# A change to a kernel

A Trainium2 kernel in Tile. Each change is traced through the code before it is run; then its result is given, and at the end why.

## The inputs

The reference program's inputs, by name, type and shape:

~~~text
x: float32 [8, 128, 36, 36]
L0_conv_c0: float32 [1, 128, 1, 1]
L0_conv_w_x: float32 [128, 128, 1, 1]
L0_conv_b_x: float32 [128]
L0_conv_w_qx: float32 [128, 128, 3, 3]
L0_conv_w_qc: float32 [128, 128, 3, 3]
L0_conv_w_kx: float32 [128, 128, 3, 3]
L0_conv_w_kc: float32 [128, 128, 3, 3]
L0_conv_w_vx: float32 [128, 128, 3, 3]
L0_conv_w_vc: float32 [128, 128, 3, 3]
L0_conv_w_z: float32 [128, 256, 1, 1]
L0_conv_b_z: float32 [128]
L0_conv_w_n: float32 [128, 256, 1, 1]
L0_conv_b_n: float32 [128]
L0_conv_w_h: float32 [128, 384, 1, 1]
L0_conv_b_h: float32 [128]
L0_conv_w_o: float32 [128, 128, 1, 1]
L0_conv_b_o: float32 [128]
L1_attn_mask: bool [4, 512]
L1_attn_Wq: float32 [128, 128]
L1_attn_bq: float32 [128]
L1_attn_Wk: float32 [128, 128]
L1_attn_bk: float32 [128]
L1_attn_w: float32 [128]
L1_attn_bw: float32 [1]
L1_ffn_gate_w: float32 [64, 128]
L1_ffn_gate_b: float32 [64]
L1_ffn_weight1: float32 [64, 129, 512]
L1_ffn_weight2: float32 [64, 513, 128]
~~~

## The kernel

This version passes the check below. Parts that the changes do not touch are left out, as marked.

~~~python
# ... lines 1 to 5 stand in the diff
from concourse.masks import make_identity
from concourse._compat import with_exitstack
F32 = mybir.dt.float32
AF = mybir.ActivationFunctionType
ALU = mybir.AluOpType
AX = mybir.AxisListType
NB, C, H, W = 8, 128, 36, 36
N = H * W
HV, WV = H - 2, W - 2
HW = W // 2
D = HV * WV
CH = 432
NCH = N // CH
RC = H // NCH
T = 108
NT = N // T
TPC = CH // T
KT = [(j, min(128, N - j)) for j in range(0, N, 128)]
NKT = len(KT)
REM = KT[-1][1]
DT = 116
DTILES = [(o, min(DT, D - o)) for o in range(0, D, DT)]
# ... lines 28 to 30 left out
E, HID, O = 64, 512, 128
NHC = HID // 128
EG = 4
NGR = E // EG
NF = 8
FIVES = 4 * 5 * (NF // 2)
SLOTS = []
for m in range(NF // 2):
    for i in range(2):
        half = (m + i) % 2
        SLOTS.append((m, [slice(64 * half + 32 * h, 64 * half + 32 * h + 32) for h in range(2)]))
# ... lines 42 to 54 stand in the diff
    tc: tile.TileContext,
    x: bass.AP,
    c0: bass.AP,
    w_x: bass.AP,
    b_x: bass.AP,
    w_q: bass.AP,
    w_k: bass.AP,
# ... lines 62 to 80 left out
):
    nc = tc.nc
    mm = nc.tensor.matmul
    ctx.enter_context(tc.manual_schedule())
    const = ctx.enter_context(tc.tile_pool(name="const", bufs=1))
    small = ctx.enter_context(tc.tile_pool(name="small", bufs=3))
    dram = ctx.enter_context(
        tc.tile_pool(name="dram", bufs=1, space=bass.MemoryType.DRAM)
    )
    def loaded(ap, name, pool=const, tag=None):
# ... lines 91 to 97 stand in the diff
    pooled = const.tile([128, E, NB], F32, tag="pooled", name="pooled")
    ident = const.tile([128, 128], F32, tag="ident", name="ident")
    make_identity(nc, ident)
    eod = dram.tile([NB, E, O], F32, tag="eod", name="eod")
    with ExitStack() as loop, ExitStack() as score:
        def pool(name, bufs, stack=loop, side="left", space=bass.MemoryType.SB):
            return stack.enter_context(
                tc.tile_pool(name=name, bufs=bufs, side=side, space=space)
# ... lines 106 to 112 stand in the diff
        kstp = pool("kstp", 3, score, "right")
        qfp = pool("qfp", NF + 1, score, "right")
        lp = pool("lp", 3, score, "right")
        rpp = pool("rpp", 3, score, "right")
        acc = pool("acc", 2, score, "right")
        ps_d = pool("ps_d", 2, score, "right", bass.MemoryType.PSUM)
        ps_n = pool("ps_n", 4, space=bass.MemoryType.PSUM)
        def big_tile(name):
            return big.tile([128, NT * 128], F32, tag="big", name=name)
        def chunk_tile(name):
            return chunks.tile([128, CH], F32, tag="chunk", name=name)
        def aux(name):
            return ps_n.tile([128, 512], F32, tag="n", name=name)
        xs = {}
# ... lines 127 to 147 stand in the diff
        nc.gpsimd.memset(ones, 1.0)
        gavg = const.tile([C, C], F32, tag="gavg", name="gavg")
        gavg3 = gavg.rearrange("p (g r) -> p g r", r=C // G)
        nc.gpsimd.memset(gavg, G / C)
        nc.gpsimd.affine_select(
            out=gavg3, in_=gavg3, compare_op=ALU.is_ge, fill=0.0, base=0,
            pattern=[[-(C // G), G], [0, C // G]], channel_multiplier=1,
        )
        nc.gpsimd.affine_select(
# ... lines 157 to 178 stand in the diff
            ve = small.tile(shape, F32, tag="ve", name="ve")
            nc.vector.tensor_scalar(ve, var, eps, None, ALU.add)
            return ve
        def rsqrt(dst, ve):
# ... lines 183 to 188 stand in the diff
            return (True, rest)
        behind = [0]
        def bmm(out, lhsT, rhs, **kw):
            behind[0] += max(out.free_size(), 128) + 20
            mm(out, lhsT, rhs, **kw)
        def turned_to(out, in_, identity):
            behind[0] += 148
            nc.tensor.transpose(out, in_, identity)
        def conv_turns(taps, rows, y0, dst, inner):
# ... lines 198 to 200 left out
            for j in range(4):
# ... lines 202 to 207 left out
                ps = ps.rearrange("p (a b) -> p a b", b=HW)
                for (t0, cols), used in ((even, j < 3), (odd, j > 0)):
                    if used:
                        d = dst[:, :, cols]
                        m = ps[:, :, t0 : t0 + d.shape[-1]]
                        if j == 0 or (j == 1 and cols is odd[1]):
                            nc.vector.tensor_copy(d, m)
                        elif j == 2 and cols is odd[1]:
                            nc.vector.tensor_sub(d, d, m)
# ... lines 217 to 248 stand in the diff
                nc.vector.bn_stats(st[:, c, :], r[:, c * CH : (c + 1) * CH])
                yield step()
            mv = small.tile([C, 2], F32, tag="gn_mv", name="gn_mv")
            nc.vector.bn_aggr(mv, st)
            yield matmuls(1)
            pm = aux("pm")
            bmm(pm[:, :1], gavg, mv[:, 0:1], start=True, stop=True)
            yield TAKE
            gm = small.tile([C, 1], F32, tag="gm", name="gm")
            nc.vector.tensor_copy(gm, pm[:, :1])
            dev = small.tile([C, 1], F32, tag="dev", name="dev")
            nc.vector.tensor_sub(dev, mv[:, 0:1], gm)
            nc.vector.scalar_tensor_tensor(dev, dev, dev, mv[:, 1:2], ALU.mult, ALU.add)
            yield matmuls(1)
            pv = aux("pgv")
# ... lines 264 to 269 stand in the diff
            wxn = chunk_tile("wxn")[:, :C]
            nc.gpsimd.tensor_scalar(wxn, wx_s, rs, None, ALU.mult)
            yield matmuls(3)
            pb = aux("pb")
            bmm(pb[:, :1], wxn, gm, start=True, stop=True)
            yield TAKE
# ... lines 276 to 278 left out
            for c in range(NCH):
# ... lines 280 to 292 left out
                yield step()
                eng.tensor_sub(u[:, 2], e1, o0)
                eng.tensor_sub(u[:, 3], o1, o0)
                yield matmuls(1)
        convolved = {}
        def grid(t, width):
# ... lines 299 to 304 stand in the diff
                )
        def layer0(b):
            r = xs[b][:, :N]
# ... lines 308 to 316 stand in the diff
                    wv_t, (r0, nr), 1, grid(v[:, r0 * WV : (r0 + nr) * WV], WV), True
                )
            yield matmuls(1)
            vw = big_tile("vw")[:DT, : NDT * C].rearrange("p (j c) -> p j c", c=C)
            for g in range(0, NDT, 4):
                some = DTILES[g : g + 4]
                tp = aux("pvw")
# ... lines 324 to 339 left out
                q = chunk_tile("q0")
# ... lines 341 to 404 left out
        def signs():
            sign = big_tile("sign")[:, : NF * 128]
            nc.gpsimd.memset(sign, 0.0)
            for n, first, half in ((5, 0, sign[:, : NF * 64]), (6, FIVES, sign[:, NF * 64 :])):
                groups = NF * 64 >> n
                for r in range(n):
                    v = half.rearrange("p (g h b l) -> p g h b l", g=groups, b=2, l=2**r)
                    for bit, value in ((0, -1.0), (1, 1.0)):
                        w = v[:, :, :, bit, :]
                        nc.gpsimd.affine_select(
                            out=w, in_=w, compare_op=ALU.not_equal, fill=value, base=-first - r,
                            pattern=[[-n, groups], [0, 2 ** (n - 1 - r)], [0, 2**r]],
# ... lines 417 to 445 stand in the diff
            nc.vector.tensor_copy(cs_s, pcs2[:, :, 0])
            nc.vector.tensor_scalar(fb_s, pcs2[:, :, 1], -SHIFT, None, ALU.add)
# ... lines 448 to 459 stand in the diff
            st = small.tile([128, NKT, 6], F32, tag="ln_st", name="ln_st")
            mv = small.tile([128, NKT, 2], F32, tag="ln_mv", name="ln_mv")
            nc.gpsimd.memset(mv, 1.0)
            yield matmuls(2)
            for g in range(0, NKT, 4):
                tp = aux("tpl")
                some = list(range(g, min(g + 4, NKT)))
# ... lines 467 to 481 left out
            full = N // 128
            nc.sync.dma_start(
                tokd[b][: full * 128].rearrange("(t p) c -> p t c", p=128), tok[:, :full, :]
            )
            o, n = KT[-1]
            nc.sync.dma_start(tokd[b][o : o + n], tok[:n, NKT - 1, :])
# ... lines 488 to 494 stand in the diff
            rs = small.tile([128, NKT], F32, tag="ln_rs", name="ln_rs")
# ... lines 496 to 516 stand in the diff
                tp = aux("tpc")
                some = list(range(g, min(g + 4, NKT)))
                for t in some:
                    o, n = KT[t]
                    turned_to(
                        tp[:, (t - g) * 128 : (t - g) * 128 + n], xh[:n, t, :C], ident[:n, :n]
                    )
                yield TAKE
                lo, hi = KT[g][0], KT[some[-1]][0] + KT[some[-1]][1]
                nc.vector.tensor_copy(xT[:, lo:hi], tp[:, : hi - lo])
                yield matmuls()
            xr = two.tile([128, C + 1], F32, tag="xr", name="xr")
# ... lines 529 to 555 stand in the diff
            bmm(pq[:, :CH], a_q[:, q * 128 : (q + 1) * 128], xT[:, c * CH : (c + 1) * CH],
               start=True, stop=True)
            yield TAKE
            nc.scalar.activation(qf[:, 0, :], pq[:, :CH], AF.Exp, bias=fb_s[:, q : q + 1])
            nc.gpsimd.tensor_scalar(
                qf[:, 1, :], qf[:, 0, :], cs_s[:, q : q + 1], None, ALU.mult
# ... lines 562 to 568 stand in the diff
                t2 = big_tile("t2").rearrange("p (t c) -> p t c", c=128)
                mv = two.tile([T, NT, 2], F32, tag="t2_mv", name="t2_mv")
                attended[b] = (t2, mv)
            t2, mv = attended[b]
# ... lines 573 to 603 stand in the diff
                    t2[:T, at, :], pa[:, :C], inv, t2[:T, at, :], ALU.mult, ALU.add
                )
# ... lines 606 to 622 stand in the diff
        def gate_logits(b, chunks):
            t2, mv = attended[b]
            if b not in logits:
                logits[b] = (
                    big_tile("probs")[:E, :N],
                    small.tile([E, NCH], F32, tag="mx", name="mx"),
                )
            pr, mx = logits[b]
# ... lines 631 to 637 left out
            def turned(c, name):
                tp = aux("tp2")
                for j in range(TPC):
                    turned_to(tp[:, j * T : (j + 1) * T], t2[:T, c * TPC + j, :], ident[:T, :T])
                return tp, chunk_tile(name)
            for c in chunks:
                tp, tt = turned(c, "t2T")
# ... lines 645 to 663 stand in the diff
                nc.vector.tensor_copy(xc, tp[:, :CH])
                yield matmuls(2)
                pg = aux("pg")
                bmm(pg[:E, :CH], gw_s, xc, start=True, stop=True)
                yield TAKE
# ... lines 669 to 673 left out
        def gate_tokens(b):
            t2, _ = attended.pop(b)
            pr, mx = logits.pop(b)
            nm = small.tile([E, 1], F32, tag="nm", name="nm")
            yield step()
            nc.vector.tensor_reduce(nm, mx, AX.X, ALU.max, negate=True)
            yield step(2)
            tot = small.tile([E, 1], F32, tag="tot", name="tot")
            nc.scalar.activation(pr, pr, AF.Exp, bias=nm, accum_out=tot)
            yield step(2)
# ... lines 684 to 691 stand in the diff
            gt = big_tile("gt")[:E, :N]
            nc.vector.match_replace(out=gt, in_to_replace=top, in_values=pr, imm_value=0.0)
            yield step(2)
            (nc.vector if b == NB - 1 else nc.gpsimd).tensor_sub(gt, pr, gt)
            nc.sync.dma_start(gd[b], gt)
            yield matmuls(3)
            half = NT // 2
# ... lines 699 to 719 left out
        def drain(*gens):
            for g in gens:
                for _ in g:
                    pass
        order = list(range(NKT - 1))
        order.insert(5, NKT - 1)
        units = [(b, c, j) for b in range(NB) for c in range(NCH) for j in order]
        slots = []
# ... lines 728 to 743 stand in the diff
            qf = qfp.tile([128, 2, CH], F32, tag="qf", name="qf")
            qf_of[b, c, q] = qf
            return query_block(b, c, q, qf)
        def products(u, k, part, outs):
            b, c, j = units[u]
            kf = kf_of[u]
            if j < NKT - 1:
                q, rows = SLOTS[k]
                for h in range(2):
# ... lines 753 to 781 stand in the diff
            u, k = slots[p]
            lq = lq_of[u, k // 2]
            o = 2 * (k % 2)
            mult = nc.vector.tensor_mul
            rem = units[u][2] == NKT - 1
            if k in DVE_PAIRS and not rem:
                if k == DVE_PAIRS[0]:
                    live["d"] = acc.tile([128, CH], F32, tag="accd", name="accd")
                    mult(live["d"], ns[0], lq[:, o, :])
                    mult(ns[1], ns[1], lq[:, o + 1, :])
                    nc.vector.tensor_add(live["d"], ns[1], live["d"])
                else:
                    for h in range(2):
                        mult(ns[h], ns[h], lq[:, o + h, :])
                    for h in range(2):
# ... lines 797 to 836 stand in the diff
                says = next(self[0], None)
                if says is None:
                    self.popleft()
                self.wants_matmuls, rest = says or (True, 0)
                self.ready = p + rest
            def due(self, p, wants_matmuls):
# ... lines 843 to 876 stand in the diff
            rem = j == NKT - 1
            if k == 0:
                prefetch(u + 2)
                if c == 0 and j == 1:
                    if b > 0:
# ... lines 882 to 891 stand in the diff
            if pending and pending[0][0] <= p:
                exps(p, *pending.popleft()[1:])
            last = p + 1 == len(slots) or slots[p + 1][0] != u
            if j == order[-1] and u + 1 < len(units) and k % 3:
                used = IN_TURN.index(SLOTS[k][0]) + 1
                if used < NF:
# ... lines 898 to 909 stand in the diff
            tc.tile_pool(name="wts", bufs=4, side="right", reuse_waits="tile")
        )
        hidp = ctx.enter_context(tc.tile_pool(name="hidp", bufs=2, side="right"))
        biases = ctx.enter_context(tc.tile_pool(name="biases", bufs=1, side="right"))
        ps_last = ctx.enter_context(
            tc.tile_pool(name="ps_last", bufs=4, side="right", space=bass.MemoryType.PSUM)
        )
        def load_experts(g):
            es = slice(g * EG, (g + 1) * EG)
            w1 = wts.tile([128, EG, HID], F32, tag="w1", name="w1")
            nc.sync.dma_start(w1, weight1[es, :128, :].rearrange("e d h -> d e h"))
            w2 = wts.tile([128, EG, NHC * O], F32, tag="w2", name="w2")
            nc.sync.dma_start(
                w2, weight2[es, :HID, :].rearrange("e (p c) o -> p e (c o)", c=NHC)
            )
# ... lines 925 to 932 stand in the diff
        pooled_s = biases.tile([128, E, 32], F32, tag="pooled_s", name="pooled_s")
        nc.gpsimd.memset(pooled_s, 0.0)
        nc.gpsimd.tensor_copy(pooled_s[:, :, : NB - 1], pooled[:, :, : NB - 1])
        drain(*urgent)
        drain(gate_tokens(NB - 1))
    last = ctx.enter_context(tc.tile_pool(name="last", bufs=1))
    def aux(name):
        return ps_last.tile([128, 512], F32, tag="aux", name=name)
    nc.vector.tensor_copy(pooled_s[:, :, NB - 1], pooled[:, :, NB - 1])
    gates, res = [], []
    for b in range(NB):
        if b % 2 == 0:
            gates.append(last.tile([128, N], F32, tag=f"gates{b}", name="gates"))
        nc.sync.dma_start(gates[b // 2][E * (b % 2) : E * (b % 2) + E], gd[b])
        res.append(big_tile("res")[:, :N])
        nc.sync.dma_start(res[b], t2d[b])
    out_s = last.tile([128, NGR, O], F32, tag="out_s", name="out_s")
    hidden, hidden_t, sums_of = {}, {}, {}
    def inner(g):
        ph = aux("phid")
# ... lines 953 to 961 stand in the diff
    def turned(g):
        x = hidden.pop(g)
        pt = aux("phT")
        for c in range(NHC):
            nc.tensor.transpose(pt[:, c * 128 : (c + 1) * 128], x[:, c::NHC], ident)
# ... lines 967 to 997 left out
        eos.append(last.tile([128, O], F32, tag=f"eo{h}", name="eo"))
# ... lines 999 to 1012 left out
def kernel(**inputs):
# ... lines 1014 to 1025 left out
    weight1, weight2 = a["L1_ffn_weight1"], a["L1_ffn_weight2"]
# ... lines 1027 to 1031 left out
        "w_q": taps(conv["w_qx"]),
        "w_k": taps(conv["w_kx"]),
        "w_v": taps(conv["w_vx"]),
        "w_vc": taps(conv["w_vc"]),
# ... lines 1036 to 1054 left out
    for name, v in laid.items():
        v = _np.ascontiguousarray(v)
        arrays[f"in_{name}_dram"] = v
        args.append(
            nc.dram_tensor(
# ... lines 1060 to 1062 left out
    args.append(nc.dram_tensor("out_0_dram", (NB, C, N), F32, kind="ExternalOutput").ap())
# ... lines 1064 to 1067 left out
~~~

## The check

Each version is built for the chip and then run in the instruction-level simulator with its race detector on. The run must end, and the outputs must be finite and agree with the reference within bounds. A version can fail by a data race, a semaphore race, a deadlock, NaN or inf, wrong values, a read of memory that it has not written, or a refusal by the build. The simulator fills memory that was never written with NaN and refuses most reads of bytes that still belong to an earlier tile. Tile gives a tile its slot at its first write; tiles of one tag take their slots in the order in which the code first writes them, while other ready work may be reordered; a deadlock over slots is found when the kernel is built. The race detector takes semaphore waits and drains, with what follows from them, as order. Queue order serves between TensorE's matmuls and transposes, except in the row-tile case below; on another engine it does not order a compute instruction's write after an earlier compute instruction's read, whatever the distance. It also counts as data races, when nothing orders them, two engines on one PSUM bank and 32-partition quadrant, reads included; two matmuls from different row tiles of one tiling mode into one bank and quadrant; and two Pool instructions in which different Q7 cores both read or both write the same 16 partitions, the cores being counted from each operand's start partition. A wait on an engine's compute instruction covers its earlier compute instructions. Most reads of SBUF or PSUM bytes last written under another tensor's name are refused, padding included.

## Change 1, to the kernel above

~~~diff
--- before.py
+++ after.py
@@ -1,5 +1,6 @@
 from collections import deque
 from contextlib import ExitStack
+from itertools import chain
 import concourse.bass as bass
 import concourse.tile as tile
 from concourse import mybir
@@ -42,13 +43,14 @@
     SLOTS.append((NF // 2 + m, [slice(64 * h, 64 * h + 64) for h in range(2)]))
 NP = len(SLOTS)
 IN_TURN = [m + i for m in range(NF // 2) for i in (0, NF // 2)]
-FIRST = 6
-NES = 9
 LAG = 3
 SHIFT = 6.5
 DVE_PAIRS = (2, 5, 8, 11)
-PACE = 350
-REM_SLOTS = [([q + m for m in range(NF // 2)], rows) for q, rows in SLOTS[:3]]
+PACE = 400
+HALVES = [slice(0, 64), slice(64, 128)]
+REM_BANKS = [[(q + i, rows) for i in range(2) for rows in HALVES] for q in (0, 2)]
+REM_BANKS.append([(NF // 2 + i, slice(0, 128)) for i in range(4)])
+REM_SLOTS = [REM_BANKS[:2], REM_BANKS[2:]]
 @with_exitstack
 def kernel_body(
     ctx: ExitStack,
@@ -91,7 +93,8 @@
         t = pool.tile(list(ap.shape), F32, tag=tag or name, name=name)
         nc.sync.dma_start(t, ap)
         return t
-    kd = [dram.tile([NKT, 128, NF * 128], F32, tag=f"kd{b % 2}", name=f"kd{b}") for b in range(NB)]
+    kd = [dram.tile([128, NF, N], F32, tag=f"kd{b % 2}", name=f"kd{b}") for b in range(NB)]
+    krd = [dram.tile([128, NF, 2 * REM], F32, tag=f"krd{b % 2}", name=f"krd{b}") for b in range(NB)]
     tokd = [dram.tile([N, C], F32, tag=f"tokd{b % 2}", name=f"tokd{b}") for b in range(NB)]
     t2d = [dram.tile([C, N], F32, tag=f"t2d{b}", name=f"t2d{b}") for b in range(NB)]
     gd = [dram.tile([E, N], F32, tag=f"gd{b}", name=f"gd{b}") for b in range(NB)]
@@ -106,7 +109,7 @@
             )
         big = pool("big", 8, ctx)
         chunks = pool("chunks", 8)
-        etp = pool("etp", NES)
+        etp = pool("etp", NKT + 1)
         one = pool("one", 1)
         two = pool("two", 2)
         kfp = pool("kfp", 3, score, "right")
@@ -127,21 +130,34 @@
         def load_x(b):
             xs[b] = big_tile(f"x{b}")
             nc.sync.dma_start(xs[b][:, :N], x[b])
+        raw_taps, turned_taps = {}, {}
+        def load_raw_taps(w, name):
+            h = big_tile(name)[:, : 12 * C].rearrange("p (y j c) -> p y j c", y=3, j=4)
+            g = w.rearrange("i (y x) o -> i y x o", x=3)
+            g1 = chunk_tile("g1")[:, : 3 * C].rearrange("p (y c) -> p y c", y=3)
+            nc.sync.dma_start(h[:, :, 0, :], g[:, :, 0, :])
+            nc.sync.dma_start(h[:, :, 3, :], g[:, :, 2, :])
+            nc.sync.dma_start(g1, g[:, :, 1, :])
+            raw_taps[name] = (h, g1)
         load_x(0)
         wx_s = loaded(w_x, "w_x")
         bx_s = loaded(b_x, "b_x")
+        load_raw_taps(w_k, "wk_t")
+        w_in = [loaded(w, "w_in", chunks, "chunk") for w in (wq1, wk1)]
+        load_raw_taps(w_v, "wv_t")
+        load_raw_taps(w_q, "wq_t")
         wh_s = loaded(w_h, "w_h")
         bh_s = loaded(b_h, "b_h")
         wo_s = loaded(w_o, "w_o")
         bo_s = loaded(b_o, "b_o")
         c0_s = loaded(c0, "c0")
-        gw_s = loaded(gate_w, "gate_w")
-        gb_s = loaded(gate_b, "gate_b")
         w1_s = loaded(w1v, "w1v")
         bq_s = loaded(bq1, "bq1")
         bk_s = loaded(bk1, "bk1")
         bw_s = const.tile([128, 1], F32, tag="bw", name="bw_s")
         nc.sync.dma_start(bw_s, bw.to_broadcast([128, 1]))
+        gw_s = loaded(gate_w, "gate_w")
+        gb_s = loaded(gate_b, "gate_b")
         neg_half = const.tile([128, NT], F32, tag="neg_half", name="neg_half")
         nc.gpsimd.memset(neg_half, -0.5)
         ones = const.tile([128, 128], F32, tag="ones", name="ones")
@@ -157,22 +173,38 @@
             out=gavg3, in_=gavg3, compare_op=ALU.is_ge, fill=0.0, base=C // G - 1,
             pattern=[[C // G, G], [0, C // G]], channel_multiplier=-1,
         )
+        pairs = const.tile([128, 2, 2], F32, tag="pairs", name="pairs")
+        nc.gpsimd.memset(pairs, 0.0)
+        for s in range(2):
+            nc.gpsimd.memset(pairs[64 * s : 64 * s + 64, 1, s : s + 1], 1.0)
+            for o in (32 * s, 64 + 32 * s):
+                nc.gpsimd.memset(pairs[o : o + 32, 0, s : s + 1], 1.0)
+        by_key = const.tile([128, 2, REM], F32, tag="by_key", name="by_key")
+        for s in range(2):
+            nc.vector.tensor_reduce(
+                by_key[:, s, :], ident.rearrange("p (b m) -> p m b", m=REM), AX.X, ALU.add
+            )
         xpad = one.tile([C, H + 2, W + 2], F32, tag="xpad", name="xpad")
         nc.gpsimd.memset(xpad, 0.0)
         xwin = one.tile([C, 4, (H + 2) * HW], F32, tag="xwin", name="xwin")
         for r in (0, H + 1):
             nc.gpsimd.memset(xwin[:, :, r * HW : (r + 1) * HW], 0.0)
-        wvc_s = big_tile("wvc_s")[:, : 9 * C]
-        nc.sync.dma_start(wvc_s, w_vc.rearrange("i t o -> i (t o)"))
-        pv = aux("pv")
-        for t in range(9):
-            mm(pv[:, :1], wvc_s[:, t * C : (t + 1) * C], c0_s, start=(t == 0), stop=(t == 8))
-        vc = small.tile([C, 1], F32, tag="vc", name="vc")
-        nc.vector.tensor_copy(vc, pv[:, :1])
-        ph = aux("ph")
-        mm(ph[:, :1], wh_s[:, 2, :], vc, start=True, stop=True)
         hb = const.tile([C, 1], F32, tag="hb", name="hb")
-        nc.vector.tensor_add(hb, ph[:, :1], bh_s)
+        def context():
+            wvc_s = big_tile("wvc_s")[:, : 9 * C]
+            nc.sync.dma_start(wvc_s, w_vc.rearrange("i t o -> i (t o)"))
+            yield
+            pv = aux("pv")
+            for t in range(9):
+                mm(pv[:, :1], wvc_s[:, t * C : (t + 1) * C], c0_s, start=(t == 0), stop=(t == 8))
+            yield
+            vc = small.tile([C, 1], F32, tag="vc", name="vc")
+            nc.vector.tensor_copy(vc, pv[:, :1])
+            yield
+            ph = aux("ph")
+            mm(ph[:, :1], wh_s[:, 2, :], vc, start=True, stop=True)
+            yield
+            nc.vector.tensor_add(hb, ph[:, :1], bh_s)
         LNEXP = "natural_log_exp_and_others"
         nc.scalar.preload_act_table_set(LNEXP)
         def plus_eps(var, eps, shape):
@@ -183,6 +215,7 @@
             p, f = dst.shape
             nc.gpsimd.tensor_tensor(dst, ve, neg_half[:p, :f], ALU.pow)
         TAKE = (False, 1)
+        ASIDE = (None, 1)
         def step(rest=1):
             return (False, rest)
         def matmuls(rest=0):
@@ -217,32 +250,29 @@
                         else:
                             nc.vector.tensor_add(d, m, d)
                 yield matmuls()
-        turned_taps = {}
-        def load_taps(w, name):
+        def turn_taps(name, eng):
+            h, g1 = raw_taps[name]
+            half = chunk_tile("half")[:, : 3 * C].rearrange("p (y c) -> p y c", y=3)
+            eng.tensor_add(half, h[:, :, 0, :], h[:, :, 3, :])
+            eng.tensor_scalar(half, half, 0.5, None, ALU.mult)
+            eng.tensor_scalar(g1, g1, 0.5, None, ALU.mult)
+            eng.tensor_add(h[:, :, 1, :], half, g1)
+            eng.tensor_sub(h[:, :, 2, :], half, g1)
+            turned_taps[name] = dram.tile([C, 12 * C], F32, tag=name, name=f"{name}_d")
+            nc.sync.dma_start(turned_taps[name], h.rearrange("p y j c -> p (y j c)"))
+        def load_taps(name):
+            if name in raw_taps:
+                return raw_taps.pop(name)[0]
             t = big_tile(name)[:, : 12 * C]
-            h = t.rearrange("p (y j c) -> p y j c", y=3, j=4)
-            if name in turned_taps:
-                nc.sync.dma_start(t, turned_taps[name])
-                return h
-            g = w.rearrange("i (y x) o -> i y x o", x=3)
-            g1 = chunk_tile("g1")[:, : 3 * C].rearrange("p (y c) -> p y c", y=3)
-            nc.sync.dma_start(h[:, :, 0, :], g[:, :, 0, :])
-            nc.sync.dma_start(h[:, :, 3, :], g[:, :, 2, :])
-            nc.sync.dma_start(g1, g[:, :, 1, :])
-            half = chunk_tile("half")[:, : 3 * C].rearrange("p (y c) -> p y c", y=3)
-            nc.vector.tensor_add(half, h[:, :, 0, :], h[:, :, 3, :])
-            nc.vector.tensor_scalar(half, half, 0.5, None, ALU.mult)
-            nc.vector.scalar_tensor_tensor(h[:, :, 1, :], g1, 0.5, half, ALU.mult, ALU.add)
-            nc.vector.scalar_tensor_tensor(h[:, :, 2, :], g1, -0.5, half, ALU.mult, ALU.add)
-            turned_taps[name] = dram.tile([C, 12 * C], F32, tag=name, name=f"{name}_d")
-            nc.sync.dma_start(turned_taps[name], t)
-            return h
+            nc.sync.dma_start(t, turned_taps[name])
+            return t.rearrange("p (y j c) -> p y j c", y=3, j=4)
         taps = {}
         def normal(b):
             if b not in xs:
                 load_x(b)
             r = xs[b][:, :N]
-            taps["k"] = load_taps(w_k, "wk_t")
+            if b > 0:
+                taps["k"] = load_taps("wk_t")
             yield step(4)
             st = small.tile([C, NCH, 6], F32, tag="gn_st", name="gn_st")
             for c in range(NCH):
@@ -264,6 +294,8 @@
             bmm(pv[:, :1], gavg, dev, start=True, stop=True)
             yield TAKE
             ve = plus_eps(pv[:, :1], 1e-5, [C, 1])
+            if b == 0:
+                turn_taps("wk_t", nc.vector)
             yield step(2)
             rs = small.tile([C, 1], F32, tag="gn_rs", name="gn_rs")
             rsqrt(rs, ve)
@@ -299,6 +331,8 @@
             return t.rearrange("p (a b) -> p a b", b=width)
         def conv_keys(b):
             k = convolved["k"] = big_tile("k0")
+            if b == 0:
+                taps["k"] = load_taps("wk_t")
             for r0, nr in KROWS:
                 yield from conv_turns(
                     taps["k"], (r0, nr), 1, grid(k[:, r0 * WV : (r0 + nr) * WV], WV), True
@@ -308,9 +342,9 @@
             k = convolved.pop("k")
             while gates:
                 yield step()
-            wv_t = load_taps(w_v, "wv_t")
+            wv_t = load_taps("wv_t")
             v = big_tile("v0")
-            wq_t = load_taps(w_q, "wq_t")
+            wq_t = load_taps("wq_t")
             yield matmuls(3)
             for r0, nr in KROWS:
                 yield from conv_turns(
@@ -417,29 +451,31 @@
                             channel_multiplier=1,
                         )
             return sign
+        feat = {}
         def features(sign):
-            feat = []
-            for name, wt in (("a_q", wq1), ("a_k", wk1)):
-                wt_s = chunk_tile("w_in")[:, :C]
-                nc.sync.dma_start(wt_s, wt)
+            for name, wt_s in zip(("a_q", "a_k"), w_in):
                 tp = aux("w_t")
                 nc.tensor.transpose(tp[:, :C], wt_s, ident)
+                yield
                 wT = chunk_tile("wT")[:, :C]
                 nc.vector.tensor_copy(wT, tp[:, :C])
+                yield
                 a = const.tile([C, NF * 128], F32, tag=name, name=name)
                 for o in range(0, NF * 128, 512):
                     pa = aux("pa")
                     mm(pa, wT, sign[:, o : o + 512], start=True, stop=True)
+                    yield
                     nc.vector.tensor_copy(a[:, o : o + 512], pa)
-                feat.append(a)
-            a_q, a_k = feat
+                feat[name] = a
             wb = small.tile([128, 2], F32, tag="wb", name="wb")
             nc.vector.tensor_copy(wb[:, 0:1], w1_s)
             nc.vector.tensor_add(wb[:, 1:2], bq_s, bk_s)
+            yield
             pcs = aux("pcs")
             for q in range(NF):
                 mm(pcs[:, 2 * q : 2 * q + 2], sign[:, q * 128 : (q + 1) * 128], wb,
                    start=True, stop=True)
+            yield
             cs_s = const.tile([128, NF], F32, tag="cs", name="cs_s")
             fb_s = const.tile([128, NF], F32, tag="fb", name="fb_s")
             pcs2 = pcs[:, : 2 * NF].rearrange("p (q t) -> p q t", t=2)
@@ -448,12 +484,14 @@
             absw = small.tile([128, 1], F32, tag="absw", name="absw")
             nc.vector.tensor_scalar(absw, w1_s, -1.0, None, ALU.mult)
             nc.vector.tensor_tensor(absw, absw, w1_s, ALU.max)
+            yield
             psw = aux("psw")
             mm(psw[:, :1], ones, absw, start=True, stop=True)
+            yield
             eb_s = const.tile([128, 1], F32, tag="eb", name="eb_s")
             nc.vector.tensor_sub(eb_s, bw_s, psw[:, :1])
-            return a_q, a_k, cs_s, fb_s, eb_s
-        prepared, made = {}, set()
+            feat.update(cs_s=cs_s, fb_s=fb_s, eb_s=eb_s)
+        prepared, made, covered = {}, set(), {}
         def tokens(b):
             r = xs.pop(b)
             tok = big_tile("tok")[:, : NKT * C].rearrange("p (t c) -> p t c", c=C)
@@ -488,7 +526,7 @@
             for t, (o, n) in enumerate(KT):
                 nc.vector.bn_stats(st[:n, t, :], tok[:n, t, :])
                 nc.vector.bn_aggr(mv[:n, t, :], st[:n, t, :])
-                if t % 3 == 2:
+                if t % 2 == 1:
                     yield step()
             ve = plus_eps(mv[:, :, 1], 1e-5, [128, NKT])
             yield step(2)
@@ -496,21 +534,14 @@
             rsqrt(rs, ve)
             xh = big_tile("xh")[:, : NKT * (C + 1)].rearrange("p (t c) -> p t c", c=C + 1)
             nc.gpsimd.memset(xh[:, :, C : C + 1], 1.0)
-            yield matmuls()
-            for g in range(0, NKT, 4):
-                tp = aux("tpn")
-                some = list(range(g, min(g + 4, NKT)))
-                for t in some:
-                    o, n = KT[t]
-                    turned_to(tp[:n, (t - g) * C : (t - g + 1) * C], r[:, o : o + n], ident)
-                yield TAKE
-                for t in some:
-                    n = KT[t][1]
-                    nc.vector.tensor_scalar(
-                        xh[:n, t, :C], tp[:n, (t - g) * C : (t - g + 1) * C],
-                        mv[:n, t, 0:1], rs[:n, t : t + 1], ALU.subtract, ALU.mult,
-                    )
-                yield matmuls()
+            yield ASIDE
+            for t, (o, n) in enumerate(KT):
+                nc.gpsimd.tensor_scalar(
+                    xh[:n, t, :C], tok[:n, t, :], mv[:n, t, 0:1], rs[:n, t : t + 1],
+                    ALU.subtract, ALU.mult,
+                )
+                if t % 3 == 2 or t == NKT - 1:
+                    yield ASIDE if t < NKT - 1 else step()
             xT = big_tile("xT")[:, :N]
             yield matmuls(2)
             for g in range(0, NKT, 4):
@@ -529,27 +560,36 @@
             for i in range(TPC):
                 nc.sync.dma_start(xr[32 * i : 32 * i + REM], xh[:REM, NKT - 1, :])
             prepared[b] = (xh, xT, xr)
-        def keys(b, tiles):
+        def keys(b, lo, hi):
             xT = prepared[b][1]
+            n = hi - lo
+            first = b == 0 and lo == 0
+            if first:
+                kf_of[0] = kfp.tile([128, NF, 128], F32, tag="kf", name="kf")
+            if hi == N:
+                kr = one.tile([128, NF, 2, REM], F32, tag="kr", name="kr")
             yield matmuls(1)
-            for t in tiles:
-                o, n = KT[t]
-                for q0 in (0, NF // 2):
-                    some = slice(q0, q0 + NF // 2)
-                    pk = aux("pk1").rearrange("p (q t) -> p q t", t=128)
-                    for q in range(NF // 2):
-                        bmm(pk[:, q, :n], a_k[:, (q0 + q) * 128 : (q0 + q + 1) * 128],
-                           xT[:, o : o + n], start=True, stop=True)
-                    yield TAKE
-                    ks = kstp.tile([128, NF // 2, 128], F32, tag="ks", name="ks")
-                    nc.scalar.activation(ks[:, :, :n], pk[:, :, :n], AF.Exp)
-                    kd3 = kd[b][t].rearrange("p (q t) -> p q t", t=128)[:, some, :]
-                    nc.sync.dma_start(kd3[:, :, :n], ks[:, :, :n])
-                    if n == REM:
-                        nc.sync.dma_start(kd3[:, :, n : 2 * n], ks[:, :, :n])
-                    if q0 > 0:
-                        made.add((b, t))
-                    yield matmuls()
+            for q in range(NF):
+                pk = aux("pk1")[:, :n]
+                bmm(pk, a_k[:, q * 128 : (q + 1) * 128], xT[:, lo:hi], start=True, stop=True)
+                yield TAKE
+                ks = kf_of[0][:, q, :] if first else kstp.tile(
+                    [128, CH], F32, tag="ks", name="ks")[:, :n]
+                nc.scalar.activation(ks, pk, AF.Exp)
+                if not first:
+                    nc.sync.dma_start(kd[b][:, q, lo:hi], ks)
+                if hi == N:
+                    for x in range(2):
+                        nc.gpsimd.tensor_scalar(
+                            kr[:, q, x, :], ks[:, n - REM :],
+                            pairs[:, q // (NF // 2), x : x + 1], None, ALU.mult,
+                        )
+                yield matmuls()
+            if hi == N:
+                nc.sync.dma_start(krd[b], kr.rearrange("p q x t -> p q (x t)"))
+            done = covered.setdefault(b, set())
+            done.update(range(lo, hi))
+            made.update((b, t) for t, (o, m) in enumerate(KT) if done.issuperset(range(o, o + m)))
         def query_block(b, c, q, qf):
             xT = prepared[b][1]
             pq = aux("pq1")
@@ -562,7 +602,6 @@
             )
             yield matmuls()
         attended = {}
-        whole = set()
         def attend(b, c, es):
             xh, _, xr = prepared[b]
             if c == 0:
@@ -573,31 +612,22 @@
             own = range(c * TPC, (c + 1) * TPC)
             for at in own:
                 nc.sync.dma_start(t2[:T, at, :], tokd[b][at * T : (at + 1) * T])
-            def attended_to(i, some):
-                pa = aux("pa1")[:T, : C + 1]
-                for j in some:
+            for i, at in enumerate(own):
+                sums = two.tile([T, C + 1], F32, tag="sums", name="sums")
+                for some in (range(6), range(6, NKT)):
+                    pa = aux("pa1")[:T, : C + 1]
+                    for j in some:
+                        if j < NKT - 1:
+                            e, v = es[j][:, i * T : (i + 1) * T], xh[:, j, :]
+                        else:
+                            rows = slice(32 * i, 32 * i + REM)
+                            e, v = es[j][rows, :T], xr[rows]
+                        bmm(pa, e, v, start=(j == some[0]), stop=(j == some[-1]))
+                    yield TAKE
                     if j < NKT - 1:
-                        e, v = es[j][:, i * T : (i + 1) * T], xh[:, j, :]
-                    else:
-                        rows = slice(32 * i, 32 * i + REM)
-                        e, v = es[j][rows, :T], xr[rows]
-                    bmm(pa, e, v, start=(j == some[0]), stop=(j == some[-1]))
-                return pa
-            sums = one.tile([T, TPC, C + 1], F32, tag="sums", name="sums")
-            for i in range(TPC):
-                pa = attended_to(i, order[:FIRST])
-                yield TAKE
-                nc.vector.tensor_copy(sums[:, i, :], pa)
-                if i == TPC - 1:
-                    live_es[0] -= FIRST
-                yield matmuls()
-            while len(es) < NKT:
-                yield step()
-            yield matmuls()
-            for i, at in enumerate(own):
-                pa = attended_to(i, order[FIRST:])
-                yield TAKE
-                nc.vector.tensor_add(pa, pa, sums[:, i, :])
+                        nc.vector.tensor_copy(sums, pa)
+                        yield matmuls()
+                nc.vector.tensor_add(pa, pa, sums)
                 inv = small.tile([T, 1], F32, tag="inv", name="inv")
                 nc.vector.reciprocal(inv, pa[:, C : C + 1])
                 nc.vector.scalar_tensor_tensor(
@@ -606,17 +636,12 @@
                 st = small.tile([T, 6], F32, tag="t2_st", name="t2_st")
                 nc.vector.bn_stats(st, t2[:T, at, :])
                 nc.vector.bn_aggr(mv[:, at, :], st)
-                if i == TPC - 1:
-                    live_es[0] -= NKT - FIRST
                 yield matmuls()
             if c == NCH - 1:
                 prepared.pop(b)
-                whole.add(b)
             if b == NB - 1:
                 yield from gate_logits(b, [c])
         def gating(b):
-            while b not in whole:
-                yield step()
             yield from gate_logits(b, range(NCH))
             yield from gate_tokens(b)
         logits = {}
@@ -645,19 +670,16 @@
                 yield TAKE
                 nc.vector.tensor_copy(tt, tp[:, :CH])
                 nc.sync.dma_start(t2d[b][:, c * CH : (c + 1) * CH], tt)
-                yield matmuls(1)
-                tp = aux("tp3")
-                for j in range(TPC):
-                    turned_to(tp[:T, j * C : (j + 1) * C], tt[:, j * T : (j + 1) * T], ident)
-                yield TAKE
-                for j in range(TPC):
-                    t = c * TPC + j
-                    nc.vector.tensor_scalar(
-                        t2[:T, t, :], tp[:T, j * C : (j + 1) * C],
-                        mv[:, t, 0:1], rs[:, t - tiles[0] : t - tiles[0] + 1],
-                        ALU.subtract, ALU.mult,
+                yield matmuls()
+            yield ASIDE
+            for c in chunks:
+                for t in range(c * TPC, (c + 1) * TPC):
+                    (nc.gpsimd if chunks[-1] > chunks[0] or c < NCH - 1 else nc.vector).tensor_scalar(
+                        t2[:T, t, :], t2[:T, t, :], mv[:, t, 0:1],
+                        rs[:, t - tiles[0] : t - tiles[0] + 1], ALU.subtract, ALU.mult,
                     )
-                yield matmuls(1)
+                yield ASIDE if c < chunks[-1] else step()
+            yield matmuls(1)
             for c in chunks:
                 tp, xc = turned(c, "xc")
                 yield TAKE
@@ -684,8 +706,11 @@
             inv = small.tile([E, 1], F32, tag="ginv", name="ginv")
             nc.vector.reciprocal(inv, tot)
             yield step()
-            nc.scalar.activation(pr, pr, AF.Copy, scale=inv)
-            yield step(2)
+            if b == NB - 1:
+                nc.scalar.activation(pr, pr, AF.Copy, scale=inv)
+            else:
+                nc.gpsimd.tensor_scalar(pr, pr, inv, None, ALU.mult)
+            yield step(3)
             top = small.tile([E, 8], F32, tag="top", name="top")
             nc.vector.max(out=top, in_=pr)
             yield step()
@@ -728,16 +753,15 @@
         for u, (b, c, j) in enumerate(units):
             slots += [(u, k) for k in range(len(REM_SLOTS) if j == NKT - 1 else NP)]
         kf_of, qf_of, lq_of, live = {}, {}, {}, {}
-        def ends(u, k):
-            return k % 2 == 1 or (units[u][2] == NKT - 1 and k == len(REM_SLOTS) - 1)
         def prefetch(u):
-            if u < len(units):
+            if u < len(units) and u not in kf_of:
                 b, c, j = units[u]
                 assert (b, j) in made
                 n = 128 if j < NKT - 1 else 32
                 kf = kfp.tile([128, NF, 128], F32, tag="kf", name="kf")
+                o = KT[j][0]
                 nc.sync.dma_start(
-                    kf[:, :, :n], kd[b][j].rearrange("p (q t) -> p q t", t=128)[:, :, :n]
+                    kf[:, :, :n], kd[b][:, :, o : o + n] if j < NKT - 1 else krd[b]
                 )
                 kf_of[u] = kf
         def new_block(b, c, q):
@@ -753,29 +777,29 @@
                     mm(outs[h][:, :CH], kf[rows[h], q, :], qf_of[b, c, q][rows[h], part, :],
                        start=True, stop=True)
                 return
-            blocks, rows = REM_SLOTS[k]
-            for i, q in enumerate(blocks):
-                for h in range(2):
-                    for s in range(TPC):
-                        mm(outs[h][32 * s : 32 * s + 32, i * T : (i + 1) * T], kf[rows[h], q, :32],
-                           qf_of[b, c, q][rows[h], part, s * T : (s + 1) * T],
-                           start=True, stop=True)
+            for out, bank in zip(outs, REM_SLOTS[k]):
+                for i, (q, rows) in enumerate(bank):
+                    mm(out[32 * i : 32 * i + 32, :CH], kf[rows, q, :32],
+                       qf_of[b, c, q][rows, part, :], start=True, stop=True)
+        def banks(u, k):
+            return 2 if units[u][2] < NKT - 1 else len(REM_SLOTS[k])
         def denominators(p):
             if p >= len(slots):
                 return
             u, k = slots[p]
             d = ps_d.tile([128, 2, 512], F32, tag="d", name="d")
-            products(u, k, 0, [d[:, h, :] for h in range(2)])
+            n = banks(u, k)
+            products(u, k, 0, [d[:, h, :] for h in range(n)])
             if k % 2 == 0:
                 lq_of[u, k // 2] = lp.tile([128, 4, CH], F32, tag="lq", name="lq")
             lq = lq_of[u, k // 2]
             o = 2 * (k % 2)
-            nc.scalar.activation(lq[:, o : o + 2, :], d[:, :, :CH], AF.Ln)
-            if ends(u, k):
-                some = lq[:, : o + 2, :]
+            nc.scalar.activation(lq[:, o : o + n, :], d[:, :n, :CH], AF.Ln)
+            if k % 2 == 1:
+                some = lq[:, : o + n, :]
                 nc.scalar.activation(some, some, AF.Exp, scale=-1.0)
         def numerators(p):
-            ns = [ps_n.tile([128, 512], F32, tag="n", name="n") for _ in range(2)]
+            ns = [ps_n.tile([128, 512], F32, tag="n", name="n") for _ in range(banks(*slots[p]))]
             products(*slots[p], 1, ns)
             return [ps[:, :CH] for ps in ns]
         def terms(p, ns):
@@ -797,40 +821,46 @@
                         nc.vector.tensor_add(live["d"], ns[h], live["d"])
             else:
                 rp = rpp.tile([128, 2, CH], F32, tag="rp", name="rp")
-                for h in range(2):
-                    mult(rp[:, h, :], ns[h], lq[:, o + h, :])
-                if k == 0:
+                for h, n in enumerate(ns):
+                    mult(rp[:, h, :], n, lq[:, o + h, :])
+                if rem:
+                    live.setdefault("rem", []).extend(rp[:, h, :] for h in range(len(ns)))
+                elif k == 0:
                     live["r"] = rp
                 elif k == 1:
                     live["p"] = acc.tile([128, 2, CH], F32, tag="accp", name="accp")
                     nc.gpsimd.tensor_add(live["p"], live["r"], rp)
                 else:
                     nc.gpsimd.tensor_add(live["p"], live["p"], rp)
-            if ends(u, k):
+            if k % 2 == 1:
                 lq_of.pop((u, k // 2))
         def sums(u):
             s = live.pop("p")
             nc.gpsimd.tensor_add(s[:, 0, :], s[:, 0, :], s[:, 1, :])
-            if units[u][2] < NKT - 1:
-                d = live.pop("d")
-                nc.gpsimd.tensor_add(d, s[:, 0, :], d)
-                return d
-            d = s[:, 0, :T]
-            nc.gpsimd.tensor_add(s[:, 0, : 2 * T], s[:, 0, : 2 * T], s[:, 0, 2 * T :])
-            nc.gpsimd.tensor_add(d, d, s[:, 0, T : 2 * T])
+            d = live.pop("d")
+            nc.gpsimd.tensor_add(d, s[:, 0, :], d)
             return d
-        es, live_es = {}, [0]
+        es = {}
         def exps(p, u, d):
             b, c, j = units[u]
-            while live_es[0] == NES:
+            while urgent and len(es.get((b, c), ())) == 1:
                 urgent.run(p)
             e = etp.tile([128, CH], F32, tag="e", name="e")
-            live_es[0] += 1
             nc.scalar.activation(e[:, : d.shape[-1]], d, AF.Exp, bias=eb_s)
-            of_chunk = es.setdefault((b, c), {})
-            of_chunk[j] = e
-            if len(of_chunk) == FIRST:
-                urgent.append(attend(b, c, of_chunk))
+            es.setdefault((b, c), {})[j] = e
+            if len(es[b, c]) == NKT:
+                urgent.append(attend(b, c, es.pop((b, c))))
+        def rem_scores(p, u, rps):
+            yield matmuls(1)
+            ps = aux("rem")
+            for h, rp in enumerate(rps):
+                for i in range(TPC):
+                    mm(ps[32 * i : 32 * i + 32, :T], by_key.rearrange("p x m -> p (x m)"),
+                       rp[:, i * T : (i + 1) * T], start=(h == 0), stop=(h == len(rps) - 1))
+            behind[0] += 3 * (T + 20)
+            yield TAKE
+            exps(p + 2, u, ps[:, :T])
+            yield matmuls()
         class Lane(deque):
             wants_matmuls, ready = True, 0
             def run(self, p):
@@ -843,34 +873,45 @@
                 return self and self.wants_matmuls == wants_matmuls and self.ready <= p
         first_of_all, urgent, gates, background = lanes = [Lane() for _ in range(4)]
         balance = [0]
-        def take_turns(p):
+        def take_turns(p, k):
             for lane in lanes:
-                if lane.due(p, False):
+                if k not in DVE_PAIRS or lane is first_of_all:
+                    if lane.due(p, False):
+                        lane.run(p)
+                elif lane.due(p, None):
                     lane.run(p)
-        def matmul_turn(p):
+        def matmul_turn(p, k):
             before = behind[0]
             for lane in lanes:
                 while lane.due(p, True) and behind[0] == before:
-                    if lane is not first_of_all and balance[0] < 0:
+                    paced = balance[0] < 0 or k + 1 in DVE_PAIRS
+                    if lane is not first_of_all and paced or lane is gates and urgent:
                         break
                     lane.run(p)
-            balance[0] = min(balance[0] - (behind[0] - before) + PACE, PACE)
-        load_x(1)
+            balance[0] = min(balance[0] - (behind[0] - before) + PACE, 2 * PACE)
         drain(normal(0))
+        for name in ("wv_t", "wq_t"):
+            turn_taps(name, nc.gpsimd)
         sign = signs()
         drain(conv_keys(0))
-        a_q, a_k, cs_s, fb_s, eb_s = features(sign)
-        drain(layer0(0), tokens(0), keys(0, order[:3]))
+        aside = chain(context(), features(sign))
+        for i, _ in enumerate(layer0(0)):
+            if i > 8:
+                next(aside, None)
+        drain(aside)
+        a_q, a_k, cs_s, fb_s, eb_s = (feat[n] for n in ("a_q", "a_k", "cs_s", "fb_s", "eb_s"))
+        drain(tokens(0), keys(0, 0, 128))
         for i, q in enumerate(IN_TURN):
             if i < 3:
                 drain(new_block(0, 0, q))
             else:
                 first_of_all.append(new_block(0, 0, q))
-        urgent.append(keys(0, order[3:]))
-        for u in range(2):
-            prefetch(u)
         for p in range(LAG):
             denominators(p)
+        drain(keys(0, 128, 512))
+        prefetch(1)
+        for lo, hi in ((512, 896), (N - REM, N), (896, N - REM)):
+            urgent.append(keys(0, lo, hi))
         pending = deque()
         for p, (u, k) in enumerate(slots):
             b, c, j = units[u]
@@ -882,10 +923,10 @@
                         gates.append(gating(b - 1))
                     if b + 1 < NB:
                         background.extend(
-                            (normal(b + 1), conv_keys(b + 1), layer0(b + 1), tokens(b + 1),
-                             keys(b + 1, range(NKT)))
+                            (normal(b + 1), conv_keys(b + 1), layer0(b + 1), tokens(b + 1))
+                            + tuple(keys(b + 1, o, o + CH) for o in range(0, N, CH))
                         )
-            take_turns(p)
+            take_turns(p, k)
             ns = numerators(p)
             denominators(p + LAG)
             terms(p, ns)
@@ -898,12 +939,14 @@
                     first_of_all.append(new_block(*units[u + 1][:2], IN_TURN[used]))
             elif j == order[-2] and last and u + 2 < len(units):
                 first_of_all.append(new_block(*units[u + 2][:2], IN_TURN[0]))
-            matmul_turn(p)
-            if last:
+            matmul_turn(p, k)
+            if last and rem:
+                first_of_all.append(rem_scores(p, u, live.pop("rem")))
+            elif last:
                 pending.append((p + 7, u, sums(u)))
         while pending:
             exps(p, *pending.popleft()[1:])
-        take_turns(len(slots))
+        take_turns(len(slots), 0)
         assert not first_of_all and not gates and not background
         score.close()
         wts = ctx.enter_context(
@@ -925,8 +968,8 @@
             return w1, w2
         urgent.run(len(slots))
         experts = [load_experts(g) for g in range(4)]
-        b1_s = biases.tile([NGR, EG, HID], F32, tag="b1", name="b1_s")
-        nc.sync.dma_start(b1_s, weight1[:, 128, :].rearrange("(g q) h -> g q h", q=EG))
+        b1_s = biases.tile([E, HID], F32, tag="b1", name="b1_s")
+        nc.sync.dma_start(b1_s, weight1[:, 128, :])
         b2_s = biases.tile([128, O], F32, tag="b2", name="b2_s")
         for h in range(2):
             nc.sync.dma_start(b2_s[E * h : E * (h + 1)], weight2[:, HID, :])
@@ -953,9 +996,9 @@
         for q in range(EG):
             mm(ph[32 * q : 32 * q + 32, :], pooled_s[:, g * EG + q, :], experts[g][0][:, q, :],
                start=True, stop=False)
-        of_group = ident[:NGR, g : g + 1].to_broadcast([NGR, 32])
         for q in range(EG):
-            mm(ph[32 * q : 32 * q + 32, :], of_group, b1_s[:, q, :], start=False, stop=True)
+            own = ident[:E, g * EG + q : g * EG + q + 1].to_broadcast([E, 32])
+            mm(ph[32 * q : 32 * q + 32, :], own, b1_s, start=False, stop=True)
         x = hidp.tile([128, HID], F32, tag="hid", name="hid")
         nc.scalar.activation(x, ph, AF.Gelu)
         hidden[g] = x
~~~

### Trace

1. Hunks in order.
- Constants: `FIRST`, `NES` go; `PACE` 400; `REM_BANKS`/`REM_SLOTS` become 2 + 1 banks.
- DRAM: `kd` becomes `[128, NF, N]`, new `krd` `[128, NF, 32]`, tags by `b % 2`.
- Pools: `etp` gets `NKT + 1` slots.
- Loads: raw taps early, into `big` and `chunk` tiles; `w_in` as chunk tiles.
- New constants `pairs` and `by_key`; `context()` and `features()` become generators.
- `turn_taps`/`load_taps` split.
- `tokens`: `xh` from `tok` on Pool, not from PSUM.
- `keys(b, lo, hi)` replaces `keys(b, tiles)`; its first call writes `kf_of[0]`; `kr` goes to `krd`.
- `attend`: one pass with `two` sums. `gate_logits`/`gate_tokens`: work moved to Pool.
- `prefetch`, `products`, `denominators`, `numerators`, `terms`, `sums`, `exps`: new remainder path; `rem_scores` is new and uses tag `n`.
- Lanes: ASIDE turns; a reordered prologue.
- Tail: `b1_s` is `[E, HID]`; the bias matmul selects by expert.

2. Constants. N = 1296, CH = 432, NCH = 3, NKT = 11, REM = 16, T = 108, TPC = 4. `order` is 0,1,2,3,4,10,5,6,7,8,9. `etp` has 12 slots. One chunk uses 11 `e` tiles and the next chunk's first takes the twelfth. `while urgent and len(es.get((b, c), ())) == 1: urgent.run(p)` then emits the whole previous `attend` before the second. That closes.

3. Remainder products. Do different row tiles meet in one bank and quadrant? Bank 0 is (0, 0:64), (0, 64:128), (1, 0:64), (1, 64:128), written to `out[32 * i : 32 * i + 32, :CH]` for i = 0..3. Each quadrant is written by one row tile only. The third bank uses rows 0:128 four times. The PSUM page makes `first_mm` clear per bank and quadrant, so each start is private. All 128 partitions by 432 columns are written before Ln reads them.

4. Masks. For q < 4, `pairs[:, 0, s]` is 1 on partitions 32s.. and 64+32s.., so inside a 64-row half column block x selects one 32-row group. For q ≥ 4 it selects one 64-row half. `kr[:, q, x, :]` is written for every q and x. Columns x·16+t then hold one group's product, as a denominator needs. `by_key` sums `ident` over b in `(b m)`, giving 1 where p mod 16 equals m, twice over, so output rows 32i..32i+31 hold 16 keys and their copy. `attend` reads `rows = slice(32 * i, 32 * i + REM)`. That agrees.

5. `rpp` has 3 slots. Does the remainder hold two too long? Rem slot k=1 is at p; rem tiles are A and B. At p+1 the next unit writes C. In `matmul_turn(p+1)`, `rem_scores` reaches `yield matmuls(1)`, ready at p+2. At p+2, k=1, `rp[:, h, :]` needs A, and `terms` is issued before that turn's `matmul_turn` issues the matmuls that free A. Is there a cycle? The rem matmuls need A and B, written at p or before, and a slot of `ps_n`. With no other `aux` tile between them, four slots hold ns(p+1) and ns(p+2); the rem tile takes ns(p+1)[0], freed by `terms(p+1)`, which writes C. TensorE work ahead of it is the numerators of p+2 and denominators of p+5. The latter wait on the `ps_d` slot freed by the Ln of p+3, whose `lq` is already available. Nothing ahead of the rem matmuls waits on the p+2 product, so no cycle follows.

6. `keys` prologue, with its lines.
`first = b == 0 and lo == 0`
`ks = kf_of[0][:, q, :] if first else kstp.tile(...)`
`if not first: nc.sync.dma_start(kd[b][:, q, lo:hi], ks)`
Calls for b = 0: (0,128), (128,512), (512,896), (1280,1296), (896,1280). The first stores its exps only in the SBUF tile of unit 0. The others store columns 128 to 1295 of `kd[0]`. Columns 0 to 127 of `kd[0]` get no write from any of these calls.

7. Does anything read those columns? `units` is `for b ... for c in range(NCH) for j in order`, so j = 0 recurs at u = 0 (c=0), u = 11 (c=1) and u = 22 (c=2). At u = 9, k = 0, `prefetch(u + 2)` is `prefetch(11)`. The guard `u not in kf_of` is keyed by unit; only `kf_of[0]` was made by `keys`, so 11 is absent. `assert (b, j) in made` passes, because `covered` was updated with range(0, 128) by the first call although no store was made. Then o = 0 and the DMA reads `kd[b][:, :, o : o + n]`, which is `kd[0][:, :, 0:128]`.

8. Could another line write them? `kd` is named in its allocation, the store in `keys`, and `prefetch`. The prologue between `drain(tokens(0), keys(0, 0, 128))` and the loop is printed in full and holds no store of columns 0 to 127. `kd2` shares the tag but is a later tile. For b ≥ 1, `first` is false, and calls (0,432), (432,864), (864,1296) store everything. So only batch 0 is short, in its second and third chunks. No instruction stores columns 0 to 127 of `kd[0]`, so the bytes have never been written.

9. Remaining places.
- `krd[0]` is written by (1280,1296), with `ks[:, n - REM :]` = 0:16.
- Unit 5 is prefetched at unit 3; `made` for tile 10 depends on `urgent` progress, which has about 36 slots. If it were late, the assertion would stop the build, but three calls of eight matmuls appear to fit.
- `xh` by `gpsimd.tensor_scalar` reads `tok` in SBUF, so no PSUM operand falls to Pool; `kr` also reads SBUF.
- `plus_eps` stays on the Vector engine.
- `b1_s` has 64 partitions and `own` broadcasts a column of `ident[:E]` to 32; the contraction is 64 on both sides.

10. Weighing. The slot wait of step 5 closes. The certain fault is step 7: at unit 9 the load for unit 11 reads 128 columns of `kd[0]` that no instruction writes, on every schedule. A build would find no cycle in it. The fill there is NaN, which would pass into denominators and Ln if the read were let through, but the unwritten read itself comes first. The forecast is a read of memory never written, with NaN as its alternative face.

Verdict before the run: it reads memory that it has not written, or goes out of bounds (chance of passing: 4 in 100).

### Result

The version produced NaN or inf.

~~~text
NonfiniteError: kd0_65 has 131072 nan elements, 100%
~~~

## Trying a fix

Steps 6 to 8 found it. The message's `kd0_65` is `kd[0]`, and its 131072 elements are 128 partitions × `NF` 8 × the 128 columns that unit 11 loads, hence 100% NaN. The guard `if not first:` is the fault; the first call must store too.

~~~diff
--- before.py
+++ after.py
@@ -577,6 +577,5 @@
                     [128, CH], F32, tag="ks", name="ks")[:, :n]
                 nc.scalar.activation(ks, pk, AF.Exp)
-                if not first:
-                    nc.sync.dma_start(kd[b][:, q, lo:hi], ks)
+                nc.sync.dma_start(kd[b][:, q, lo:hi], ks)
                 if hi == N:
                     for x in range(2):
~~~

The eight added stores fill `kd[0][:, q, 0:128]`, so all 1296 columns are written before units 11 and 22 load them. They only read `kf_of[0]`, which stays valid until unit 3 takes its slot, and Tile makes that load wait for them. No tile is added. A value error that the NaN hid remains possible. Chance of passing: 85 in 100.

The patched version passed the check.

The run confirms that the skipped store was the fault that stopped this version: with it restored, the check passes; the patched version was not run on a chip. The patch cures the fault by writing the missing columns. It keeps the direct use of `kf_of[0]` by unit 0 and gives up only the omission of eight stores. No other printed place needs mending for the check. The change's other hunks passed together, so none is proven alone.

## Why change 1 failed

The rule is the simulator's: memory never written holds NaN. The `made` set does not enforce it, since `covered` records columns computed, stored or not. Before the change `keys` stored each tile to `kd` without a condition, and units 0 and 1 were loaded from there as well, so later chunks found tile 0. A chip would be harmed too: with no store for those bytes, chunks 1 and 2 of batch 0 would use whatever DRAM held (not run).

The trace in hindsight. Steps 6 and 7 decided it and hold: the store is skipped, and tile 0 is loaded again for later chunks. The result shows the form of the fault: the check reported NaN, which step 10 had as the "alternative face", and not the refusal that it put first.

Step 8 looks for other writers in printed lines; the message bears it out. Step 5 on slots rests partly on a guess about allocation, and step 9 has only "appear to fit" for `made`. The patched version passed with neither place changed, which settles both for the check.

To carry over. When a change hands a computed tile directly to its first consumer and skips the store, list every later iteration that loads the same region from memory, and do not trust a bookkeeping set that is updated whether or not the store happened.
